# Start-up initialisation of the query and key stacks divided between GpSimd and VectorE, with the semaphores that announce it

A Trainium2 kernel in raw Bass, reviewed for correctness before it was run.

## The reference

~~~python
import numpy as np
import jax
import jax.numpy as jnp
def _softmax(x, axis=-1):
    return jax.nn.softmax(x, axis=axis)
def _gelu(x):
    return jax.nn.gelu(x, approximate=True)
def _silu(x):
    return jax.nn.silu(x)
def _sigmoid(x):
    return jax.nn.sigmoid(x)
def _layernorm(x, axis=-1, eps=1e-05):
    m = jnp.mean(x, axis=axis, keepdims=True)
    v = jnp.var(x, axis=axis, keepdims=True)
    return (x - m) / jnp.sqrt(v + eps)
def _scatter_add(tgt, idx, src, axis=0):
    return tgt.at[idx].add(src)
def _segment_sum(src, seg, n):
    return jax.ops.segment_sum(src, seg, n)
kernel_name = 'mk_seq_postln_d1_jaxref_r8_846206'
def setup_inputs(seed: int=0):
    np.random.seed(seed)
    _w = jnp.asarray
    def _L0_attn_setup():
        import jax, jax.numpy as jnp
        import numpy as np
        D_MODEL = 256
        N_HEADS = 16
        D_HEAD = D_MODEL // N_HEADS
        B, S = (2, 256)
        EPS = 1e-05
        def _mhsa(X, ln_g, ln_b, Wq, bq, Wk, bk, Wv, bv, Wo, bo):
            n_ctx = X.shape[-2]
            mu = jnp.mean(X, axis=-1, keepdims=True)
            var = jnp.mean(jnp.square(X - mu), axis=-1, keepdims=True)
            Xn = (X - mu) * jax.lax.rsqrt(var + EPS) * ln_g + ln_b
            def split_heads(t):
                return t.reshape(t.shape[:-1] + (N_HEADS, D_HEAD)).swapaxes(-2, -3)
            Q = split_heads(Xn @ Wq + bq)
            K = split_heads(Xn @ Wk + bk)
            V = split_heads(Xn @ Wv + bv)
            scores = jnp.einsum('bhqd,bhkd->bhqk', Q, K) / jnp.sqrt(jnp.float32(D_HEAD))
            causal = jnp.tril(jnp.ones((n_ctx, n_ctx), dtype=bool))
            scores = jnp.where(causal, scores, jnp.float32(-jnp.inf))
            A = jax.nn.softmax(scores, axis=-1)
            AV = jnp.einsum('bhqk,bhkd->bhqd', A, V)
            AV = AV.swapaxes(-2, -3).reshape(X.shape[:-1] + (D_MODEL,))
            return AV @ Wo + bo
        key = jax.random.key(seed)
        ks = jax.random.split(key, 10)
        sd = 1.0 / np.sqrt(D_MODEL)
        inp = {'X': jax.random.normal(ks[0], (B, S, D_MODEL), dtype=jnp.float32), 'ln_g': jnp.ones((D_MODEL,), jnp.float32), 'ln_b': jnp.zeros((D_MODEL,), jnp.float32), 'Wq': jax.random.uniform(ks[1], (D_MODEL, D_MODEL), jnp.float32, -sd, sd), 'bq': jax.random.uniform(ks[2], (D_MODEL,), jnp.float32, -sd, sd), 'Wk': jax.random.uniform(ks[3], (D_MODEL, D_MODEL), jnp.float32, -sd, sd), 'bk': jax.random.uniform(ks[4], (D_MODEL,), jnp.float32, -sd, sd), 'Wv': jax.random.uniform(ks[5], (D_MODEL, D_MODEL), jnp.float32, -sd, sd), 'bv': jax.random.uniform(ks[6], (D_MODEL,), jnp.float32, -sd, sd), 'Wo': jax.random.uniform(ks[7], (D_MODEL, D_MODEL), jnp.float32, -sd, sd), 'bo': jax.random.uniform(ks[8], (D_MODEL,), jnp.float32, -sd, sd)}
        return inp
    _L0_attn_in = _L0_attn_setup()
    def _L0_ffn_setup():
        import jax, jax.numpy as jnp
        import numpy as np
        B, S, D, K, R = (4, 256, 256, 8, 64)
        key = jax.random.key(seed)
        ks = jax.random.split(key, 7)
        x = jax.random.normal(ks[0], (B, S, D), dtype=jnp.float32)
        U = jax.random.normal(ks[1], (K, D, R), dtype=jnp.float32) * 0.02
        V = jax.random.normal(ks[2], (K, R, D), dtype=jnp.float32) * 0.02
        W1 = jax.random.normal(ks[3], (D, D), dtype=jnp.float32) * 0.02
        b1 = jnp.zeros((D,), dtype=jnp.float32)
        W2 = jax.random.normal(ks[4], (D, K), dtype=jnp.float32) * 0.02
        b2 = jnp.zeros((K,), dtype=jnp.float32)
        return {'x': x, 'U': U, 'V': V, 'W1': W1, 'b1': b1, 'W2': W2, 'b2': b2}
    _L0_ffn_in = _L0_ffn_setup()
    _d = {'L0_attn_X': _L0_attn_in['X'], 'L0_attn_ln_g': _L0_attn_in['ln_g'], 'L0_attn_ln_b': _L0_attn_in['ln_b'], 'L0_attn_Wq': _L0_attn_in['Wq'], 'L0_attn_bq': _L0_attn_in['bq'], 'L0_attn_Wk': _L0_attn_in['Wk'], 'L0_attn_bk': _L0_attn_in['bk'], 'L0_attn_Wv': _L0_attn_in['Wv'], 'L0_attn_bv': _L0_attn_in['bv'], 'L0_attn_Wo': _L0_attn_in['Wo'], 'L0_attn_bo': _L0_attn_in['bo'], 'L0_ffn_U': _L0_ffn_in['U'], 'L0_ffn_V': _L0_ffn_in['V'], 'L0_ffn_W1': _L0_ffn_in['W1'], 'L0_ffn_b1': _L0_ffn_in['b1'], 'L0_ffn_W2': _L0_ffn_in['W2'], 'L0_ffn_b2': _L0_ffn_in['b2']}
    _x0 = _d['L0_attn_X']
    _d['L0_attn_X'] = jax.random.normal(jax.random.fold_in(jax.random.key(seed), 1), (2, 1024, 256), dtype=_x0.dtype)
    del _x0
    return _d
def reference(L0_attn_X, L0_attn_ln_g, L0_attn_ln_b, L0_attn_Wq, L0_attn_bq, L0_attn_Wk, L0_attn_bk, L0_attn_Wv, L0_attn_bv, L0_attn_Wo, L0_attn_bo, L0_ffn_U, L0_ffn_V, L0_ffn_W1, L0_ffn_b1, L0_ffn_W2, L0_ffn_b2):
    def _L0_attn_ref(X, ln_g, ln_b, Wq, bq, Wk, bk, Wv, bv, Wo, bo):
        import jax, jax.numpy as jnp
        import numpy as np
        D_MODEL = 256
        N_HEADS = 16
        D_HEAD = D_MODEL // N_HEADS
        B, S = (2, 256)
        EPS = 1e-05
        def _mhsa(X, ln_g, ln_b, Wq, bq, Wk, bk, Wv, bv, Wo, bo):
            n_ctx = X.shape[-2]
            mu = jnp.mean(X, axis=-1, keepdims=True)
            var = jnp.mean(jnp.square(X - mu), axis=-1, keepdims=True)
            Xn = (X - mu) * jax.lax.rsqrt(var + EPS) * ln_g + ln_b
            def split_heads(t):
                return t.reshape(t.shape[:-1] + (N_HEADS, D_HEAD)).swapaxes(-2, -3)
            Q = split_heads(Xn @ Wq + bq)
            K = split_heads(Xn @ Wk + bk)
            V = split_heads(Xn @ Wv + bv)
            scores = jnp.einsum('bhqd,bhkd->bhqk', Q, K) / jnp.sqrt(jnp.float32(D_HEAD))
            causal = jnp.tril(jnp.ones((n_ctx, n_ctx), dtype=bool))
            scores = jnp.where(causal, scores, jnp.float32(-jnp.inf))
            A = jax.nn.softmax(scores, axis=-1)
            AV = jnp.einsum('bhqk,bhkd->bhqd', A, V)
            AV = AV.swapaxes(-2, -3).reshape(X.shape[:-1] + (D_MODEL,))
            return AV @ Wo + bo
        return _mhsa(X, ln_g, ln_b, Wq, bq, Wk, bk, Wv, bv, Wo, bo)
    def _L0_ffn_ref(x, U, V, W1, b1, W2, b2):
        import jax, jax.numpy as jnp
        import numpy as np
        B, S, D, K, R = (4, 256, 256, 8, 64)
        h = jax.nn.relu(jnp.einsum('bsd,de->bse', x, W1) + b1)
        alpha = jax.nn.softmax(jnp.einsum('bse,ek->bsk', h, W2) + b2, axis=-1)
        vx = jnp.einsum('krd,bsd->bskr', V, x)
        uvx = jnp.einsum('kdr,bskr->bskd', U, vx)
        out = jnp.einsum('bsk,bskd->bsd', alpha, uvx)
        return out
    x = L0_attn_X
    x = _layernorm(x + _L0_attn_ref(x, L0_attn_ln_g, L0_attn_ln_b, L0_attn_Wq, L0_attn_bq, L0_attn_Wk, L0_attn_bk, L0_attn_Wv, L0_attn_bv, L0_attn_Wo, L0_attn_bo), axis=-1)
    x = _layernorm(x + _L0_ffn_ref(x, L0_ffn_U, L0_ffn_V, L0_ffn_W1, L0_ffn_b1, L0_ffn_W2, L0_ffn_b2), axis=-1)
    return x
_drawn_inputs = setup_inputs
def setup_inputs(seed=0):
    import zlib
    import numpy as np
    out = dict(_drawn_inputs(seed))
    spreads = {'L0_attn_ln_g': (1.0, 0.6),
     'L0_attn_ln_b': (0.0, 0.1),
     'L0_ffn_b1': (0.0, 0.8),
     'L0_ffn_b2': (0.0, 0.8)}
    factors = {'L0_attn_Wq': 4.252,
     'L0_attn_bq': 8.0,
     'L0_attn_Wk': 4.257,
     'L0_attn_bk': 64.0,
     'L0_ffn_U': 3.13,
     'L0_ffn_V': 3.131,
     'L0_ffn_W1': 8.0,
     'L0_ffn_W2': 8.0,
     'L0_attn_bv': 2.737}
    for name, (base, spread) in spreads.items():
        noise = np.random.default_rng([zlib.crc32(name.encode()), seed]).standard_normal(out[name].shape)
        drawn = base * np.exp(spread * noise) if base else spread * noise
        out[name] = jnp.asarray(drawn.astype(out[name].dtype))
    for name, factor in factors.items():
        out[name] = (out[name] * factor).astype(out[name].dtype)
    return out
~~~

## The kernel before

This version passed the check below.

~~~python
from contextlib import ExitStack
import concourse.bass as bass
from concourse import mybir
ALU = mybir.AluOpType
ACT = mybir.ActivationFunctionType
AX = mybir.AxisListType
F32 = mybir.dt.float32
F32R = mybir.dt.float32r
BF16 = mybir.dt.bfloat16
I32 = mybir.dt.int32
P = 128
HEADS = 16
DH = 16
HPG = 4
VW = 32
CHUNK = 512
TPC = CHUNK // P
LN_EPS = 1e-5
MASKED = -1e30
RSQRT_MAGIC = float(0x5F3759DF)
RING = 3
STACKS = 3
PROBS = 3
PARTS = 3
HALF = PARTS * DH
def max_units(tiles):
    units = []
    for t in range(tiles):
        for k0 in range(0, (t + 1) * P, CHUNK):
            w = min(CHUNK, (t + 1) * P - k0)
            n = 4 if w == P else 2 if w == 2 * P else 1
            units += [(t, k0, w, tuple(range(j, j + n)), k0 + w == (t + 1) * P) for j in range(0, HPG, n)]
    return units
def score_steps(tiles):
    return [(c, kt, max(kt * P, c * CHUNK), kt == TPC * (c + 1) - 1)
            for c in range(tiles // TPC) for kt in range(TPC * (c + 1))]
def attention_order(b, groups, tiles, beside):
    units, steps = max_units(tiles), score_steps(tiles)
    U, ST = len(units), len(steps)
    per_chunk = [sum(u[0] // TPC == c for u in units) for c in range(tiles // TPC)]
    starts = [s for s in range(ST) if s == 0 or steps[s][0] != steps[s - 1][0]]
    order, issued, due = [], 0, []
    def issue_max(upto):
        nonlocal issued
        while issued < min(upto, groups * U):
            g, u = divmod(issued, U)
            order.append(("max", b, g, u))
            issued += 1
            c = units[u][0] // TPC
            if u == U - 1 or units[u + 1][0] // TPC != c:
                order.append(("split", b, g, c))
                due.append((issued + 3, g, c))
            while due and issued >= due[0][0]:
                order.append(("rows", b, *due.pop(0)[1:]))
    def target(k):
        first, second = per_chunk[0] + 6, U + 8
        if k < starts[1]:
            return first + (second - first) * k / starts[1]
        return second + (groups * U - second) * (k - starts[1]) / ((groups - 1) * ST - starts[1])
    issue_max(per_chunk[0] + 6)
    for k in range(groups * ST + 1):
        g, s = divmod(k, ST)
        for j in range(HPG):
            if k < groups * ST:
                if j == 0 and s in starts:
                    c = steps[s][0]
                    issue_max(g * U + sum(per_chunk[:c + 1]))
                    while due and (due[0][1], due[0][2]) <= (g, c):
                        order.append(("rows", b, *due.pop(0)[1:]))
                order.append(("score", b, g, s, j))
            issue_max(int(target(k + (j + 1) / HPG)))
            if k >= 2 and steps[(k - 2) % ST][3]:
                pg, pc = (k - 2) // ST, steps[(k - 2) % ST][0]
                if j == 1:
                    order.append(("drain", b, pg, pc))
                if j == 3:
                    order.append(("turn", b, pg, pc))
        if k:
            order.append(("value", b, *divmod(k - 1, ST)))
        order += beside.get(k, [])
    return order + [("drain", b, groups - 1, steps[-1][0]), ("turn", b, groups - 1, steps[-1][0])]
def program_order(batches, groups, tiles, parts):
    C = tiles // TPC
    ks, pairs = range(parts), range(0, tiles, 2)
    def chunk_tiles(c):
        return range(c * TPC, (c + 1) * TPC)
    def begin(b):
        o = []
        for c in range(C):
            o += [("xt", b, c, k) for k in ks]
            o += [("qk", b, m, c, w) for m in ks for w in range(2)]
            o.append(("stack", b, 0, c))
        return o + [("v", b, t) for t in pairs] + [("stack", b, g, c) for g in (1, 2) for c in range(C)]
    order = [("load", 0)] + [("ln1", 0, c) for c in range(C)]
    ST = len(score_steps(tiles))
    for b in range(batches):
        order += begin(b)
        last = (groups - 1) * ST
        beside = {
            last + 6: [("ot", b, 0, k) for k in ks] + [("r1", b, t) for t in pairs if t in chunk_tiles(0)] + [("ln2", b, 0)],
            last + 9: [("x1t", b, 0, k) for k in ks],
            last + 10: [("h", b, 0, k) for k in ks],
            last + 11: [("lg", b, 0)],
            last + 12: [("weigh", b, 0)],
        }
        for g in range(STACKS, groups):
            beside[(g - STACKS + 1) * ST] = [("stack", b, g, c) for c in range(C)]
        order += attention_order(b, groups, tiles, beside)
        order += [("ot", b, 1, k) for k in ks] + [("alpha", b, 0)]
        order += [("r1", b, t) for t in pairs if t in chunk_tiles(1)] + [("ln2", b, 1)]
        order += [("vx", b, 0), ("vx", b, 1), ("avt", b, 0), ("avt", b, 1)]
        order += [("x1t", b, 1, k) for k in ks] + [("h", b, 1, k) for k in ks] + [("lg", b, 1), ("weigh", b, 1)]
        if b + 1 < batches:
            order.append(("load", b + 1))
        order += [("vx", b, 2), ("u", b, 0), ("avt", b, 2), ("vx", b, 3), ("u", b, 1), ("alpha", b, 1)]
        for t in range(4, tiles + 2):
            order += [("vx", b, t)] * (t < tiles) + [("avt", b, t - 1)] * (t <= tiles) + [("u", b, t - 2)]
            if t == 6:
                order.append(("ln3", b, 0))
                order += [("ln1", b + 1, 0)] * (b + 1 < batches)
            if t == tiles - 1:
                order += [("ln1", b + 1, 1)] * (b + 1 < batches)
        order.append(("ln3", b, 1))
    return order
def block_kernel(nc, x, vecs, rows, wq, wk, wv, wo, w1, w2, vt, ut, out):
    NB, S, D = x.shape
    T = S // P
    C = S // CHUNK
    KC = D // P
    E = w2.shape[1]
    ER = vt.shape[1]
    RC = ER // P
    G = HEADS // HPG
    PAIRS = HPG // 2
    units, steps = max_units(T), score_steps(T)
    U, ST = len(units), len(steps)
    order = program_order(NB, G, T, KC)
    x_v = x.rearrange("b (t p) d -> b p t d", p=P)
    out_v = out.rearrange("b (t p) d -> b p t d", p=P)
    with ExitStack() as ctx:
        def sb(name, shape, dt=F32):
            return ctx.enter_context(nc.sbuf_tensor(name, shape, dt))
        def sem(name):
            return ctx.enter_context(nc.semaphore(name))
        w_qk = sb("w_qk", [P, KC, 2, D])
        w_v = sb("w_v", [P, KC, D])
        w_o = sb("w_o", [P, KC, D])
        w_1 = sb("w_1", [P, KC, D])
        w_2 = sb("w_2", [P, KC, E])
        v_t = sb("v_t", [P, KC, ER])
        u_t = sb("u_t", [P, RC, D])
        cols = sb("cols", [P, 5, KC])
        flat = sb("flat", [P, 2 * D + E])
        ident = sb("ident", [P, P])
        ident_b = sb("ident_b", [P, P], BF16)
        mask = sb("mask", [P, P], BF16)
        x_in = sb("x_in", [P, T, D])
        x1 = sb("x1", [P, T, D])
        qk = sb("qk", [P, 2, PARTS, C, KC, CHUNK])
        va = sb("va", [P, T, HEADS, VW])
        stq = [sb(f"stq{i}", [P, C, HPG, CHUNK], F32R) for i in range(STACKS)]
        stk = [sb(f"stk{i}", [P, C, PAIRS, CHUNK], F32R) for i in range(STACKS)]
        pr = [sb(f"pr{i}", [P, HPG, CHUNK]) for i in range(PROBS)]
        mx = sb("mx", [P, 2, 2, HPG, TPC])
        mhl = sb("mhl", [P, 2, 2, HPG, TPC], F32R)
        mrow = sb("mrow", [2 * HPG * TPC, 2, P], F32R)
        av_raw = sb("av_raw", [P, 2, CHUNK])
        rs = sb("rs", [P, TPC, HPG])
        st6 = sb("st6", [P, T, 6])
        mv = sb("mv", [P, T, 2])
        nv = sb("nv", [P, 4, TPC])
        rstd = sb("rstd", [P, T])
        lg = sb("lg", [P, C, TPC, E])
        le = sb("le", [P, C, TPC, E])
        sm = sb("sm", [P, C, TPC])
        alpha = sb("alpha", [P, C, TPC, E])
        qk_flat = qk[:].rearrange("p w r c m s -> p (w r c m s)")
        o_t, x1_t, h_t = (qk_flat[:, i * KC * S:(i + 1) * KC * S].rearrange("p (k s) -> p k s", k=KC) for i in range(3))
        xh, y = (pr[i][:].rearrange("p h (t d) -> p (h t) d", d=D) for i in range(2))
        o_sb = x1
        xt = pr[2][:].rearrange("p (c k) s -> p c k s", c=C)
        avx, avt = pr[2][:, 0:2, :], pr[2][:, 2:4, :]
        ps = ctx.enter_context(nc.psum_tensor("ps", [P, 8, CHUNK], F32))
        values_bank, turn_bank = ps[:, 6, :], ps[:, 7, :]
        s_cols = sem("s_cols")
        s_flat = sem("s_flat")
        s_w = {n: sem(f"s_w_{n}") for n in ("qk", "v", "o", "1", "2", "vt", "ut")}
        s_x = [sem(f"s_x{i}") for i in range(T // 2)]
        s_ident = sem("s_ident")
        s_mask = sem("s_mask")
        s_stack_init = sem("s_stack_init")
        s_ones = sem("s_ones")
        s_bo = sem("s_bo")
        s_dve = sem("s_dve")
        s_xh = sem("s_xh")
        s_act_full = sem("s_act_full")
        s_act_free = sem("s_act_free")
        s_dve_full = sem("s_dve_full")
        s_dve_free = sem("s_dve_free")
        s_high = sem("s_high")
        s_copied = sem("s_copied")
        s_stack = [[sem(f"s_stack{i}_{c}") for c in range(C)] for i in range(STACKS)]
        s_split = sem("s_split")
        s_turned = sem("s_turned")
        s_turn_free = sem("s_turn_free")
        s_rows = [sem(f"s_rows{i}") for i in range(2)]
        s_causal = sem("s_causal")
        s_value = sem("s_value")
        s_drain = sem("s_drain")
        s_x1 = sem("s_x1_done")
        s_logits = sem("s_logits")
        s_weighed = sem("s_weighed")
        s_y = sem("s_y")
        s_out = sem("s_out")
        def count(*kinds):
            return {ev: n + 1 for n, ev in enumerate(e for e in order if e[0] in kinds)}
        n_act = count("xt", "score", "ot", "x1t", "h", "avt")
        n_dve = count("qk", "v", "max", "r1", "lg", "vx", "u")
        n_high = count("qk")
        n_ln1, n_ln2, n_weigh = count("ln1"), count("ln2"), count("weigh")
        n_logits = count("lg")
        n_split, n_rows = count("split"), count("rows")
        n_turn = count("rows", "turn")
        n_value, n_drain = count("value"), count("drain")
        on_diagonal = [s for s, (c, kt, q0, _) in enumerate(steps) if q0 == kt * P]
        n_causal = {ev: n + 1 for n, ev in enumerate(e for e in order if e[0] == "value" and e[3] in on_diagonal)}
        LOADS = 16 * 3
        def act_bank(ev):
            return ps[:, RING + (n_act[ev] - 1) % RING, :]
        def dve_bank(ev):
            return ps[:, (n_dve[ev] - 1) % RING, :]
        def probs(b, g, s):
            return pr[(n_value["value", b, g, s] - 1) % PROBS]
        def stack_of(b, g):
            return (b * G + g) % STACKS
        def last_step(c):
            return [s for s in range(ST) if steps[s][0] == c][-1]
        def span(c):
            return slice(c * CHUNK, (c + 1) * CHUNK)
        def tile(t):
            return slice(t * P, (t + 1) * P)
        block = ctx.enter_context(nc.Block())
        @block.sync
        def _(sp):
            def weight(dst, src, name):
                sp.dma_start(dst, src.rearrange("(k p) n -> p k n", p=P)).then_inc(s_w[name], 16)
            for ev in order:
                kind, b = ev[:2]
                if kind == "load":
                    for i in range(T // 2):
                        if b and i == 0:
                            sp.wait_ge(s_x1, n_ln2["ln2", b - 1, C - 1])
                        sp.dma_start(x_in[:, 2 * i:2 * i + 2, :], x_v[b, :, 2 * i:2 * i + 2, :]).then_inc(s_x[i], 16)
                        if b == 0 and i == 1:
                            sp.dma_start(cols[:], vecs.rearrange("p (v k) -> p v k", v=5)).then_inc(s_cols, 16)
                            weight(w_qk[:, :, 0, :], wq, "qk")
                            weight(w_qk[:, :, 1, :], wk, "qk")
                    if b == 0:
                        sp.dma_start(flat[:], rows.partition_broadcast(P)).then_inc(s_flat, 16)
                        weight(w_v[:], wv, "v")
                if kind == "stack":
                    _, _, g, c = ev
                    sp.wait_ge(s_dve_free, n_dve["qk", b, KC - 1, c, 1])
                    sp.wait_ge(s_copied, n_high["qk", b, KC - 1, c, 1])
                    n = b * G + g
                    if n < STACKS:
                        sp.wait_ge(s_stack_init, 2 * (n + 1))
                    else:
                        sp.wait_ge(s_value, n_value["value", *divmod(n - STACKS, G), ST - 1])
                    loaded = s_stack[stack_of(b, g)][c]
                    sp.dma_start(stk[stack_of(b, g)][0:2 * HALF, c].bitcast(F32),
                                 qk[g * 2 * DH:(g + 1) * 2 * DH, 1, :, c]).then_inc(loaded, 16)
                    for i in range(2):
                        at = (2 * g + i) * DH
                        sp.dma_start(stq[stack_of(b, g)][i * HALF:(i + 1) * HALF, c, 2 * i:2 * i + 2].bitcast(F32),
                                     qk[at:at + DH, 0, :, c]).then_inc(loaded, 16)
                    if n == 0 and c == C - 1:
                        weight(w_o[:], wo, "o")
                        weight(w_1[:], w1, "1")
                        weight(w_2[:], w2, "2")
                        weight(v_t[:], vt, "vt")
                        weight(u_t[:], ut, "ut")
                if kind == "rows":
                    _, _, g, c = ev
                    sp.wait_ge(s_turn_free, n_turn[ev])
                    sp.dma_start(stq[stack_of(b, g)][2 * HALF:2 * HALF + 2, c].bitcast(F32),
                                 mrow[:, c, :].bitcast(F32)).then_inc(s_rows[c], 16)
                if kind == "ln3":
                    c = ev[2]
                    for i in range(c * TPC // 2, (c + 1) * TPC // 2):
                        sp.wait_ge(s_y, b * T + 2 * i + 2)
                        sp.dma_start(out_v[b, :, 2 * i:2 * i + 2, :], y[:, 2 * i:2 * i + 2, :]).then_inc(s_out, 16)
            sp.wait_ge(s_out, NB * 16 * (T // 2))
        @block.gpsimd
        def _(pool):
            pool.memset(ident[:], 0.0).then_inc(s_ident, 1)
            pool.wait_ge(s_ident, 1)
            pool.affine_select(out=ident[:], in_=ident[:], compare_op=ALU.not_equal, fill=1.0, base=0,
                               pattern=[[-1, P]], channel_multiplier=1).then_inc(s_ident, 1)
            pool.memset(ident_b[:], 0.0).then_inc(s_mask, 1)
            pool.memset(mask[:], 0.0).then_inc(s_mask, 1)
            pool.wait_ge(s_mask, 2)
            pool.affine_select(out=ident_b[:], in_=ident_b[:], compare_op=ALU.not_equal, fill=1.0, base=0,
                               pattern=[[-1, P]], channel_multiplier=1).then_inc(s_mask, 1)
            pool.affine_select(out=mask[:], in_=mask[:], compare_op=ALU.is_ge, fill=MASKED, base=0,
                               pattern=[[-1, P]], channel_multiplier=1).then_inc(s_mask, 1)
            pool.memset(va[:, :, :, DH:], 1.0).then_inc(s_ones, 1)
            for ev in order:
                kind, b = ev[:2]
                if kind == "ln1":
                    c = ev[2]
                    pool.wait_ge(s_flat, 16)
                    pool.wait_ge(s_xh, n_ln1[ev])
                    for t in range(c * TPC, (c + 1) * TPC):
                        pool.tensor_tensor(x_in[:, t, :], x_in[:, t, :], flat[:, D:2 * D], ALU.add).then_inc(s_bo, 1)
                if kind == "qk":
                    _, _, m, c, w = ev
                    pool.wait_ge(s_high, n_high[ev])
                    pool.tensor_copy(qk[:, w, 1 + w, c, m], qk[:, w, 0, c, m]).then_inc(s_copied, 1)
                if kind == "value" and ev in n_causal:
                    _, _, g, s = ev
                    q0 = steps[s][2]
                    blk = probs(b, g, s)[:, :, q0 % CHUNK:q0 % CHUNK + P]
                    pool.wait_ge(s_act_free, n_act["score", b, g, s, HPG - 1])
                    pool.affine_select(out=blk, in_=blk, compare_op=ALU.is_ge, fill=0.0, base=0,
                                       pattern=[[0, HPG], [1, P]], channel_multiplier=-1).then_inc(s_causal, 1)
        @block.scalar
        def _(act):
            act.wait_ge(s_cols, 16)
            for ev in order:
                kind, b = ev[:2]
                if kind in ("xt", "ot", "x1t", "h"):
                    _, _, c, k = ev
                    act.wait_ge(s_act_full, n_act[ev])
                    if kind == "xt":
                        ins = nc.scalar.activation(xt[:, c, k, :], act_bank(ev), ACT.Identity,
                                                   scale=cols[:, 0, k:k + 1], bias=cols[:, 1, k:k + 1])
                    elif kind == "h":
                        ins = nc.scalar.activation(h_t[:, k, span(c)], act_bank(ev), ACT.Relu, bias=cols[:, 4, k:k + 1])
                    else:
                        ins = nc.scalar.activation((o_t if kind == "ot" else x1_t)[:, k, span(c)], act_bank(ev), ACT.Copy)
                    ins.then_inc(s_act_free, 1)
                if kind == "qk":
                    _, _, m, c, w = ev
                    act.wait_ge(s_dve_full, n_dve[ev])
                    nc.scalar.activation(qk[:, w, 0, c, m].bitcast(F32R), dve_bank(ev),
                                         ACT.Identity, bias=cols[:, 2 + w, m:m + 1]).then_inc(s_high, 1)
                if kind == "score":
                    _, _, g, s, j = ev
                    c, kt, q0, _ = steps[s]
                    n = n_value["value", b, g, s]
                    if j == 0 and n > PROBS:
                        act.wait_ge(s_value, n - PROBS)
                    if j == 0 and b and g == 0 and s == 0:
                        act.wait_ge(s_out, b * 16 * (T // 2))
                    act.wait_ge(s_act_full, n_act[ev])
                    nc.scalar.activation(probs(b, g, s)[:, j, q0 - c * CHUNK:], act_bank(ev)[:, q0 - c * CHUNK:],
                                         ACT.Exp, scale=DH ** -0.5).then_inc(s_act_free, 1)
                if kind == "drain":
                    _, _, g, c = ev
                    act.wait_ge(s_value, n_value["value", b, g, last_step(c)])
                    n = n_drain[ev]
                    if n > 2:
                        before = [e for e in order if e[0] == "drain"][n - 3]
                        act.wait_ge(s_turned, n_turn["turn", *before[1:]])
                    nc.scalar.activation(av_raw[:, n % 2, :], values_bank, ACT.Copy).then_inc(s_drain, 1)
                if kind == "weigh":
                    c = ev[2]
                    act.wait_ge(s_logits, n_logits["lg", b, c])
                    nc.scalar.activation(le[:, c], lg[:, c], ACT.Exp).then_inc(s_weighed, 1)
                if kind == "avt":
                    t = ev[2]
                    act.wait_ge(s_act_full, n_act[ev])
                    if t >= 2:
                        act.wait_ge(s_dve_full, n_dve["u", b, t - 2])
                    nc.scalar.activation(avt[:, t % 2, :], act_bank(ev), ACT.Copy).then_inc(s_act_free, 1)
        @block.vector
        def _(dve):
            done = [0]
            def link(ins):
                done[0] += 1
                ins.then_inc(s_dve, 1)
                dve.wait_ge(s_dve, done[0])
            def make_rstd(c):
                v, i, yy, t = (nv[:, n, :] for n in range(4))
                link(nc.vector.tensor_scalar(v, mv[:, c * TPC:(c + 1) * TPC, 1], LN_EPS, None, ALU.add))
                link(nc.vector.tensor_scalar(i.bitcast(I32), v.bitcast(I32), 1, None, ALU.logical_shift_right))
                link(nc.vector.tensor_scalar(yy.bitcast(I32), i.bitcast(I32), -1.0, RSQRT_MAGIC, ALU.mult, ALU.add))
                for step in range(3):
                    link(nc.vector.tensor_tensor(t, yy, yy, ALU.mult))
                    link(nc.vector.scalar_tensor_tensor(i, t, -0.5, v, ALU.mult, ALU.mult))
                    dst = rstd[:, c * TPC:(c + 1) * TPC] if step == 2 else yy
                    link(nc.vector.scalar_tensor_tensor(dst, i, 1.5, yy, ALU.add, ALU.mult))
            def layer_norm(c, dst, src, sem_, each=False):
                ts = range(c * TPC, (c + 1) * TPC)
                for t in ts:
                    ins = nc.vector.bn_stats(st6[:, t, :], src[:, t, :])
                link(ins)
                for t in ts:
                    ins = nc.vector.bn_aggr(mv[:, t, :], st6[:, t, :])
                link(ins)
                make_rstd(c)
                for t in ts:
                    ins = nc.vector.tensor_scalar(dst[:, t, :], src[:, t, :], mv[:, t, 0:1], rstd[:, t:t + 1],
                                                  ALU.subtract, ALU.mult)
                    if each or t == ts[-1]:
                        ins.then_inc(sem_, 1)
            for i in range(STACKS):
                nc.vector.memset(stk[i][2 * HALF:2 * HALF + 2].bitcast(F32), -1.0).then_inc(s_stack_init, 1)
                nc.vector.memset(stq[i][0:2 * HALF].bitcast(F32), 0.0).then_inc(s_stack_init, 1)
            for ev in order:
                kind, b = ev[:2]
                if kind == "ln1":
                    c = ev[2]
                    for i in range(c * TPC // 2, (c + 1) * TPC // 2):
                        dve.wait_ge(s_x[i], 16 * (b + 1))
                    layer_norm(c, xh, x_in, s_xh)
                if kind == "qk":
                    _, _, m, c, w = ev
                    if n_high[ev] == 1:
                        dve.wait_ge(s_cols, 16)
                        dve.wait_ge(s_flat, 16)
                    dve.wait_ge(s_high, n_high[ev])
                    nc.vector.scalar_tensor_tensor(
                        qk[:, w, 2 - w, c, m].bitcast(F32R), dve_bank(ev), cols[:, 2 + w, m:m + 1],
                        qk[:, w, 0, c, m], ALU.add, ALU.subtract).then_inc(s_dve_free, 1)
                if kind == "v":
                    t = ev[2]
                    dve.wait_ge(s_dve_full, n_dve[ev])
                    nc.vector.tensor_tensor(
                        va[:, t:t + 2, :, 0:DH],
                        dve_bank(ev).rearrange("p (t h d) -> p t h d", t=2, h=HEADS),
                        flat[:, 0:D].rearrange("p (h d) -> p h d", h=HEADS).unsqueeze(1).to_broadcast([P, 2, HEADS, DH]),
                        ALU.add).then_inc(s_dve_free, 1)
                if kind == "max":
                    _, _, g, u = ev
                    t, k0, w, heads, _ = units[u]
                    dve.wait_ge(s_dve_full, n_dve[ev])
                    dst = mx[:, t // TPC, k0 // CHUNK, heads[0]:heads[-1] + 1, t % TPC]
                    src = dve_bank(ev)[:, 0:len(heads) * w].rearrange("p (h k) -> p h k", k=w)
                    nc.vector.tensor_reduce(dst, src, AX.X, ALU.max).then_inc(s_dve_free, 1)
                    last_max = n_dve[ev]
                if kind == "split":
                    _, _, g, c = ev
                    dve.wait_ge(s_dve_free, last_max)
                    whole = mx[:, c, 0]
                    if c:
                        link(nc.vector.tensor_tensor(whole, mx[:, c, 0], mx[:, c, 1], ALU.max))
                    if n_split[ev] > 2:
                        dve.wait_ge(s_turned, n_turn["rows", *divmod(b * G + g - 1, G), c])
                    link(nc.vector.tensor_copy(mhl[:, c, 0], whole))
                    nc.vector.tensor_tensor(mhl[:, c, 1], whole, mhl[:, c, 0].bitcast(F32),
                                            ALU.subtract).then_inc(s_split, 1)
                if kind == "rows":
                    _, _, g, c = ev
                    dve.wait_ge(s_turned, n_turn[ev])
                    if b * G + g:
                        dve.wait_ge(s_rows[c], 16 * (b * G + g))
                    nc.vector.tensor_copy(mrow[:, c, :], turn_bank[0:2 * HPG * TPC, 0:P]).then_inc(s_turn_free, 1)
                if kind == "turn":
                    _, _, g, c = ev
                    dve.wait_ge(s_turned, n_turn[ev])
                    o4 = turn_bank.rearrange("p (t h v) -> p t h v", t=TPC, h=HPG)
                    link(nc.vector.reciprocal(rs[:], o4[:, :, :, DH]))
                    nc.vector.tensor_tensor(
                        o_sb[:, c * TPC:(c + 1) * TPC, g * HPG * DH:(g + 1) * HPG * DH].rearrange(
                            "p t (h d) -> p t h d", h=HPG),
                        o4[:, :, :, 0:DH], rs[:].unsqueeze(3).to_broadcast([P, TPC, HPG, DH]),
                        ALU.mult).then_inc(s_turn_free, 1)
                if kind == "r1":
                    t = ev[2]
                    dve.wait_ge(s_dve_full, n_dve[ev])
                    dve.wait_ge(s_bo, b * T + t + 2)
                    nc.vector.tensor_tensor(x_in[:, t:t + 2, :], dve_bank(ev).rearrange("p (t d) -> p t d", t=2),
                                            x_in[:, t:t + 2, :], ALU.add).then_inc(s_dve_free, 1)
                    dve.wait_ge(s_dve_free, n_dve[ev])
                if kind == "ln2":
                    layer_norm(ev[2], x1, x_in, s_x1)
                if kind == "lg":
                    c = ev[2]
                    dve.wait_ge(s_dve_full, n_dve[ev])
                    b2 = flat[:, 2 * D:].unsqueeze(1).to_broadcast([P, TPC, E])
                    nc.vector.tensor_tensor(lg[:, c], dve_bank(ev)[:, 0:TPC * E].rearrange("p (t e) -> p t e", t=TPC), b2,
                                            ALU.add).then_inc(s_dve_free, 1)
                    dve.wait_ge(s_dve_free, n_dve[ev])
                    link(nc.vector.tensor_reduce(sm[:, c], lg[:, c], AX.X, ALU.max))
                    nc.vector.tensor_tensor(lg[:, c], lg[:, c], sm[:, c].unsqueeze(2).to_broadcast([P, TPC, E]),
                                            ALU.subtract).then_inc(s_logits, 1)
                if kind == "alpha":
                    c = ev[2]
                    dve.wait_ge(s_weighed, n_weigh["weigh", b, c])
                    link(nc.vector.tensor_reduce(sm[:, c], le[:, c], AX.X, ALU.add))
                    link(nc.vector.reciprocal(sm[:, c], sm[:, c]))
                    link(nc.vector.tensor_tensor(alpha[:, c], le[:, c], sm[:, c].unsqueeze(2).to_broadcast([P, TPC, E]),
                                                 ALU.mult))
                if kind == "vx":
                    t = ev[2]
                    dve.wait_ge(s_dve_full, n_dve[ev])
                    if t >= 2:
                        dve.wait_ge(s_act_full, n_act["avt", b, t - 2])
                    nc.vector.tensor_tensor(
                        avx[:, t % 2, :].rearrange("p (e r) -> p e r", e=E),
                        dve_bank(ev).rearrange("p (e r) -> p e r", e=E),
                        alpha[:, t // TPC, t % TPC, :].unsqueeze(2).to_broadcast([P, E, ER // E]),
                        ALU.mult).then_inc(s_dve_free, 1)
                if kind == "u":
                    t = ev[2]
                    dve.wait_ge(s_dve_full, n_dve[ev])
                    nc.vector.tensor_tensor(x1[:, t, :], dve_bank(ev)[:, 0:D], x1[:, t, :], ALU.add).then_inc(s_dve_free, 1)
                    last_sum = n_dve[ev]
                if kind == "ln3":
                    dve.wait_ge(s_dve_free, last_sum)
                    layer_norm(ev[2], y, x1, s_y, each=True)
        @block.tensor
        def _(pe):
            def take_act(ev):
                if n_act[ev] > RING:
                    pe.wait_ge(s_act_free, n_act[ev] - RING)
                return act_bank(ev)
            def take_dve(ev):
                if n_dve[ev] > RING:
                    pe.wait_ge(s_dve_free, n_dve[ev] - RING)
                return dve_bank(ev)
            def take_turn(ev):
                if n_turn[ev] > 1:
                    pe.wait_ge(s_turn_free, n_turn[ev] - 1)
            def weights(name, b, n=16):
                if b == 0:
                    pe.wait_ge(s_w[name], n)
            def turn(bank, src, c, k):
                for i in range(TPC):
                    last = nc.tensor.transpose(bank[:, tile(i)], src[:, c * TPC + i, tile(k)], ident[:])
                return last
            def product(out_, lhs, rhs, n):
                for k in range(n):
                    last = nc.tensor.matmul(out_, lhs(k), rhs(k), start=(k == 0), stop=(k == n - 1))
                return last
            pe.wait_ge(s_ident, 2)
            for ev in order:
                kind, b = ev[:2]
                if kind in ("xt", "ot", "x1t"):
                    _, _, c, k = ev
                    bank = take_act(ev)
                    if kind == "xt":
                        pe.wait_ge(s_xh, n_ln1["ln1", b, c])
                        src = xh
                    if kind == "ot":
                        pe.wait_ge(s_turn_free, n_turn["turn", b, G - 1, c])
                        src = o_sb
                    if kind == "x1t":
                        pe.wait_ge(s_x1, n_ln2["ln2", b, c])
                        src = x1
                    turn(bank, src, c, k).then_inc(s_act_full, 1)
                if kind == "qk":
                    _, _, m, c, w = ev
                    bank = take_dve(ev)
                    weights("qk", b, 32)
                    pe.wait_ge(s_act_free, n_act["xt", b, c, KC - 1])
                    product(bank, lambda k: w_qk[:, k, w, tile(m)], lambda k: xt[:, c, k, :], KC).then_inc(s_dve_full, 1)
                if kind == "v":
                    t = ev[2]
                    bank = take_dve(ev)
                    weights("v", b)
                    for i in range(2):
                        c, n = divmod(t + i, TPC)
                        last = product(bank[:, i * D:(i + 1) * D], lambda k: xt[:, c, k, tile(n)], lambda k: w_v[:, k, :], KC)
                    last.then_inc(s_dve_full, 1)
                if kind == "max":
                    _, _, g, u = ev
                    t, k0, w, heads, diagonal = units[u]
                    q, k = stq[stack_of(b, g)], stk[stack_of(b, g)]
                    if t % TPC == 0 and k0 == 0 and heads[0] == 0:
                        pe.wait_ge(s_stack[stack_of(b, g)][t // TPC], LOADS * ((b * G + g) // STACKS + 1))
                        if b == 0 and g == 0:
                            pe.wait_ge(s_mask, 4)
                    bank = take_dve(ev)
                    for i, j in enumerate(heads):
                        last = nc.tensor.matmul(bank[:, i * w:(i + 1) * w], q[0:2 * HALF, t // TPC, j, tile(t % TPC)],
                                                k[0:2 * HALF, k0 // CHUNK, j % 2, 0:w], start=True, stop=not diagonal)
                        if diagonal:
                            last = nc.tensor.matmul(bank[:, (i + 1) * w - P:(i + 1) * w], ident_b[:], mask[:],
                                                    start=False, stop=True)
                    last.then_inc(s_dve_full, 1)
                if kind == "rows":
                    _, _, g, c = ev
                    pe.wait_ge(s_split, n_split["split", b, g, c])
                    take_turn(ev)
                    nc.tensor.transpose(turn_bank[0:2 * HPG * TPC, 0:P],
                                        mhl[:, c].rearrange("p a h t -> p (a h t)").bitcast(F32),
                                        ident[:]).then_inc(s_turned, 1)
                if kind == "score":
                    _, _, g, s, j = ev
                    c, kt, q0, _ = steps[s]
                    if kt == 0 and j == 0:
                        pe.wait_ge(s_rows[c], 16 * (b * G + g + 1))
                    bank = take_act(ev)
                    nc.tensor.matmul(bank[:, q0 - c * CHUNK:], stk[stack_of(b, g)][0:2 * HALF + 2, kt // TPC, j % 2, tile(kt % TPC)],
                                     stq[stack_of(b, g)][0:2 * HALF + 2, c, j, q0 - c * CHUNK:],
                                     start=True, stop=True).then_inc(s_act_full, 1)
                if kind == "value":
                    _, _, g, s = ev
                    c, kt, q0, ends = steps[s]
                    if ev in n_causal:
                        pe.wait_ge(s_causal, n_causal[ev])
                    else:
                        pe.wait_ge(s_act_free, n_act["score", b, g, s, HPG - 1])
                    if n_value[ev] == 1:
                        pe.wait_ge(s_ones, 1)
                    if kt == 0:
                        pe.wait_ge(s_dve_free, n_dve["v", b, T - 2])
                        if n_drain["drain", b, g, c] > 1:
                            pe.wait_ge(s_drain, n_drain["drain", b, g, c] - 1)
                    for j in range(HPG):
                        last = nc.tensor.matmul(values_bank[j * VW:(j + 1) * VW, q0 - c * CHUNK:],
                                                va[:, kt, g * HPG + j, :], probs(b, g, s)[:, j, q0 - c * CHUNK:],
                                                start=(kt == 0), stop=ends)
                    last.then_inc(s_value, 1)
                if kind == "turn":
                    _, _, g, c = ev
                    n = n_drain["drain", b, g, c]
                    pe.wait_ge(s_drain, n)
                    take_turn(ev)
                    for i in range(TPC):
                        last = nc.tensor.transpose(turn_bank[:, tile(i)], av_raw[:, n % 2, tile(i)], ident[:])
                    last.then_inc(s_turned, 1)
                if kind == "r1":
                    t = ev[2]
                    bank = take_dve(ev)
                    weights("o", b)
                    pe.wait_ge(s_act_free, n_act["ot", b, t // TPC, KC - 1])
                    for i in range(2):
                        last = product(bank[:, i * D:(i + 1) * D], lambda k: o_t[:, k, tile(t + i)], lambda k: w_o[:, k, :], KC)
                    last.then_inc(s_dve_full, 1)
                if kind == "h":
                    _, _, c, m = ev
                    bank = take_act(ev)
                    weights("1", b)
                    pe.wait_ge(s_act_free, n_act["x1t", b, c, KC - 1])
                    product(bank, lambda k: w_1[:, k, tile(m)], lambda k: x1_t[:, k, span(c)], KC).then_inc(s_act_full, 1)
                if kind == "lg":
                    c = ev[2]
                    bank = take_dve(ev)
                    weights("2", b)
                    pe.wait_ge(s_act_free, n_act["h", b, c, KC - 1])
                    for i in range(TPC):
                        last = product(bank[:, i * E:(i + 1) * E], lambda k: h_t[:, k, tile(c * TPC + i)],
                                       lambda k: w_2[:, k, :], KC)
                    last.then_inc(s_dve_full, 1)
                if kind == "vx":
                    t = ev[2]
                    bank = take_dve(ev)
                    weights("vt", b)
                    product(bank, lambda k: x1_t[:, k, tile(t)], lambda k: v_t[:, k, :], KC).then_inc(s_dve_full, 1)
                if kind == "avt":
                    t = ev[2]
                    bank = take_act(ev)
                    pe.wait_ge(s_dve_free, n_dve["vx", b, t])
                    for r in range(RC):
                        last = nc.tensor.transpose(bank[:, tile(r)], avx[:, t % 2, tile(r)], ident[:])
                    last.then_inc(s_act_full, 1)
                if kind == "u":
                    t = ev[2]
                    bank = take_dve(ev)
                    weights("ut", b)
                    pe.wait_ge(s_act_free, n_act["avt", b, t])
                    product(bank[:, 0:D], lambda k: avt[:, t % 2, tile(k)], lambda k: u_t[:, k, :], RC).then_inc(s_dve_full, 1)
def kernel(**inputs):
    import numpy as np
    import concourse.bacc as bacc
    from concourse.bass_utils import run_bass_kernel_spmd
    a = {k: np.asarray(v) for k, v in inputs.items()}
    x = a["L0_attn_X"]
    D = x.shape[-1]
    n = D // P
    def by_pairs(v):
        return v.reshape(-1, HEADS // HPG, 2, n, DH).transpose(0, 3, 1, 2, 4).reshape(v.shape)
    def by_partition(v):
        return v.reshape(n, P).T
    vecs = np.concatenate([by_partition(v) for v in (
        a["L0_attn_ln_g"], a["L0_attn_ln_b"], by_pairs(a["L0_attn_bq"]), by_pairs(a["L0_attn_bk"]), a["L0_ffn_b1"])], axis=1)
    rows = np.concatenate([a["L0_attn_bv"], a["L0_attn_bo"], a["L0_ffn_b2"]])
    ins = {
        "x": x, "vecs": vecs, "rows": rows,
        "wq": by_pairs(a["L0_attn_Wq"]), "wk": by_pairs(a["L0_attn_Wk"]), "wv": a["L0_attn_Wv"], "wo": a["L0_attn_Wo"],
        "w1": a["L0_ffn_W1"], "w2": a["L0_ffn_W2"],
        "vt": a["L0_ffn_V"].transpose(2, 0, 1).reshape(D, -1),
        "ut": a["L0_ffn_U"].transpose(0, 2, 1).reshape(-1, D),
    }
    nc = bacc.Bacc("TRN2", target_bir_lowering=False, num_devices=1)
    arrays, args = {}, []
    for name, v in ins.items():
        v = np.ascontiguousarray(v)
        arrays[f"in_{name}"] = v
        args.append(nc.dram_tensor(f"in_{name}", v.shape, mybir.dt.from_np(v.dtype), kind="ExternalInput").ap())
    out = nc.dram_tensor("out_y", x.shape, mybir.dt.from_np(x.dtype), kind="ExternalOutput").ap()
    block_kernel(nc, *args, out)
    r = run_bass_kernel_spmd(nc, [arrays], core_ids=[0])
    return r.results[0]["out_y"]
~~~

## The change

The three query stacks `stq` need zeros in rows 0 to 95, and the three key stacks `stk` need -1 in rows 96 and 97, before attention starts. The change moves the large zero fills from VectorE to GpSimd, so that VectorE reaches the first layer norm sooner. The first stack is cleared early in the GpSimd program and the other two after the constants are built. `s_stack_init` now counts only the zero fills, and a new semaphore `s_minus` tells TensorE that the -1 rows are in place before the first score matmul.

~~~diff
--- before.py
+++ after.py
@@ -188,8 +188,9 @@
         s_x = [sem(f"s_x{i}") for i in range(T // 2)]
         s_ident = sem("s_ident")
         s_mask = sem("s_mask")
         s_stack_init = sem("s_stack_init")
+        s_minus = sem("s_minus")
         s_ones = sem("s_ones")
         s_bo = sem("s_bo")
         s_dve = sem("s_dve")
         s_xh = sem("s_xh")
@@ -263,9 +264,9 @@
                     sp.wait_ge(s_dve_free, n_dve["qk", b, KC - 1, c, 1])
                     sp.wait_ge(s_copied, n_high["qk", b, KC - 1, c, 1])
                     n = b * G + g
                     if n < STACKS:
-                        sp.wait_ge(s_stack_init, 2 * (n + 1))
+                        sp.wait_ge(s_stack_init, n + 1)
                     else:
                         sp.wait_ge(s_value, n_value["value", *divmod(n - STACKS, G), ST - 1])
                     loaded = s_stack[stack_of(b, g)][c]
                     sp.dma_start(stk[stack_of(b, g)][0:2 * HALF, c].bitcast(F32),
@@ -293,8 +294,9 @@
             sp.wait_ge(s_out, NB * 16 * (T // 2))
         @block.gpsimd
         def _(pool):
             pool.memset(ident[:], 0.0).then_inc(s_ident, 1)
+            pool.memset(stq[0][0:2 * HALF].bitcast(F32), 0.0).then_inc(s_stack_init, 1)
             pool.wait_ge(s_ident, 1)
             pool.affine_select(out=ident[:], in_=ident[:], compare_op=ALU.not_equal, fill=1.0, base=0,
                                pattern=[[-1, P]], channel_multiplier=1).then_inc(s_ident, 1)
             pool.memset(ident_b[:], 0.0).then_inc(s_mask, 1)
@@ -304,8 +306,10 @@
                                pattern=[[-1, P]], channel_multiplier=1).then_inc(s_mask, 1)
             pool.affine_select(out=mask[:], in_=mask[:], compare_op=ALU.is_ge, fill=MASKED, base=0,
                                pattern=[[-1, P]], channel_multiplier=1).then_inc(s_mask, 1)
             pool.memset(va[:, :, :, DH:], 1.0).then_inc(s_ones, 1)
+            for i in range(1, STACKS):
+                pool.memset(stq[i][0:2 * HALF].bitcast(F32), 0.0).then_inc(s_stack_init, 1)
             for ev in order:
                 kind, b = ev[:2]
                 if kind == "ln1":
                     c = ev[2]
@@ -405,10 +409,9 @@
                                                   ALU.subtract, ALU.mult)
                     if each or t == ts[-1]:
                         ins.then_inc(sem_, 1)
             for i in range(STACKS):
-                nc.vector.memset(stk[i][2 * HALF:2 * HALF + 2].bitcast(F32), -1.0).then_inc(s_stack_init, 1)
-                nc.vector.memset(stq[i][0:2 * HALF].bitcast(F32), 0.0).then_inc(s_stack_init, 1)
+                nc.vector.memset(stk[i][2 * HALF:2 * HALF + 2].bitcast(F32), -1.0).then_inc(s_minus, 1)
             for ev in order:
                 kind, b = ev[:2]
                 if kind == "ln1":
                     c = ev[2]
@@ -591,8 +594,10 @@
                 if kind == "score":
                     _, _, g, s, j = ev
                     c, kt, q0, _ = steps[s]
                     if kt == 0 and j == 0:
+                        if b == g == c == 0:
+                            pe.wait_ge(s_minus, STACKS)
                         pe.wait_ge(s_rows[c], 16 * (b * G + g + 1))
                     bank = take_act(ev)
                     nc.tensor.matmul(bank[:, q0 - c * CHUNK:], stk[stack_of(b, g)][0:2 * HALF + 2, kt // TPC, j % 2, tile(kt % TPC)],
                                      stq[stack_of(b, g)][0:2 * HALF + 2, c, j, q0 - c * CHUNK:],
~~~

## The check

The check is the build for the chip, then a run in the instruction-level simulator with its race detector on. The run must end, and the outputs must be finite and agree with the reference within bounds. The ways it can end:

A. it passes
B. a data race: two accesses to the same memory (SBUF, PSUM or DRAM) that nothing orders, a PSUM bank conflict among them
C. a semaphore race: a wait that different increments can meet, or an increment or clear that is not ordered with a wait and can change what the wait sees
D. deadlock or hang: instructions wait on each other for ever, whether the build finds the cycle, the simulator stops, or the run times out
E. NaN or inf turns up in an output or on the way
F. wrong values: finite, but they differ from the reference by more than the check allows
G. a read of memory that was never written or still holds another tile's data, or an access out of bounds
H. the build refuses the kernel: no space, an operand or instruction that the hardware rules do not allow, or a check of the builder such as low-precision accumulation
I. the chip stops the program with an error

## The review, before the run

**Zero rows of `stq`, against the stack DMAs.** GpSimd writes `stq[i][0:2 * HALF]`, and the SP DMAs then overwrite part of it. SP now runs `sp.wait_ge(s_stack_init, n + 1)` for n = 0, 1, 2. GpSimd clears stack 0 first, directly after `ident`, and stacks 1 and 2 in the loop `range(1, STACKS)`. The count therefore reaches 1, 2, 3 in stack order, and wait n+1 can only be met once memset n is complete.

All three increments come from one in-order engine. The kernel already uses partial waits on GpSimd counts in this way, with `s_bo` and `s_copied`. No VectorE increment of `s_stack_init` remains, so increments from two engines cannot mix.

**Zero rows of `stq`, against the matmuls.** The max matmul reads all of rows 0:96, including zeros that no DMA overwrites. The order runs from memset to `s_stack_init`, to the SP wait, to the DMA, to `s_stack[...]`, to the PE wait for `LOADS * (...)`. SP waits before the DMAs of both chunks, and PE waits at the first unit of each chunk. From n = 3 onward a stack is reused behind `s_value`; the DMAs rewrite the same blocks, so the zeros survive.

**-1 rows of `stk`.** VectorE writes `stk[i][96:98]`. The only reader is the score matmul, which takes `0:2 * HALF + 2`. The max matmul stops at row 96, so it does not need these rows.

Since `s_stack_init` no longer covers this write, `pe.wait_ge(s_minus, STACKS)` does. Its guard is `kt == 0 and j == 0` with `b == g == c == 0`, which is event `("score", 0, 0, 0, 0)`. `attention_order` emits that event at k = 0 before any other score, so every later score follows it on PE. Three memsets give three increments, the wait is for three, and all stacks are covered at once.

**`stk` DMAs beside the -1 memset.** They touch rows 0:96 against rows 96:98, so the bytes are disjoint. SP also waits for `s_dve_free` from a `qk` event, which VectorE issues after its memsets.

**The rows DMA.** It writes `stq` rows 96:98 after `s_turn_free`. These rows are disjoint from the GpSimd fill, and the write comes after the max phase of that chunk.

**Deadlock.** GpSimd's added memsets wait for nothing beyond `s_ident` 1 and `s_mask` 2, both raised by its own earlier instructions. VectorE's -1 memsets come first in its program and wait for nothing. The new PE wait therefore depends only on start-up work, and the SP wait has no path back to SP.

**Other start-up users of GpSimd.** `s_ident` still ends at 2 and `s_mask` at 4. `s_ones` is raised before the later fills. The `ln1` additions and `qk` copies may start later, but their consumers wait on `s_bo` and `s_copied`. VectorE starts `ln1` earlier, but still behind `s_x[i]`, and its `flat` and `cols` reads keep their waits.

**Legality.** The memset has SBUF output only, so GpSimd may do it. It starts at partition 0 with 96 partitions and a 4-D pattern, as the `va` memset already has. The bitcast to F32 over an F32R tensor is the form VectorE used on the same bytes. One more semaphore brings the total to around fifty, against the 256 on the core, of which some are reserved.

**Uninitialised reads.** All of `stq[0..2]` rows 0:96 and all of `stk[0..2]` rows 96:98 are still written, over every chunk and head.

**Numerics.** The stored values and the arithmetic are unchanged.

**Least trusted place.** The removal of the -1 rows from the `s_stack_init` chain deserves the least trust, because a score placed before the guarded one would not be behind the `s_minus` wait. The event order rules that out.

A 95%, B 1.5%, C 1%, D 0.5%, E 0.3%, F 0.4%, G 0.5%, H 0.7%, I 0.1%

Forecast: A

## The result

The version passed the check.

## An earlier try

An earlier version of this change failed with a data race:

~~~text
RaceCondition: Serialization hazard (Pool instruction with Q7 core 6 writing SBUF partitions 96-111 then Pool instruction with Q7 core 0 writing SBUF partitions 96-111): the earlier instruction is Pool instruction #12 and engine Pool is only synchronized with Pool instructions through #10 when the current instruction issues; two Q7 cores both reading, or both writing, the same 16 SBUF partitions at the same time can corrupt data and hang the Pool engine (seen on trn2 hardware). Make the Pool engine wait for the earlier instruction's completion before it issues the current one.
Earlier instruction:
I-230 :  PL TensorScalarAffineSelect out=[dt.bfloat16@mask_set:[[128, 128], [1, 128]]] in=[R[Pool_val_-246811958_231], dt.bfloat16@mask_set:[[128, 128], [1, 128]]] base=0 pattern=[[-1, 128]] channel_multiplier=1 compare_op=AluOpType.is_ge fill_value=nan  update:S[s_mask]++1
Current instruction:
I-234 :  PL Memset wait:S[s_stack_init]>=1 out=[dt.float32@stk0_set+196608:[[2048, 2], [1, 2048]]] mode=Const constant=3212836864  update:S[s_stack_init]++1
~~~

From that version to this one:

~~~diff
--- before.py
+++ after.py
@@ -189,6 +189,7 @@
         s_ident = sem("s_ident")
         s_mask = sem("s_mask")
         s_stack_init = sem("s_stack_init")
+        s_minus = sem("s_minus")
         s_ones = sem("s_ones")
         s_bo = sem("s_bo")
         s_dve = sem("s_dve")
@@ -264,7 +265,7 @@
                     sp.wait_ge(s_copied, n_high["qk", b, KC - 1, c, 1])
                     n = b * G + g
                     if n < STACKS:
-                        sp.wait_ge(s_stack_init, 2 * (n + 1))
+                        sp.wait_ge(s_stack_init, n + 1)
                     else:
                         sp.wait_ge(s_value, n_value["value", *divmod(n - STACKS, G), ST - 1])
                     loaded = s_stack[stack_of(b, g)][c]
@@ -305,15 +306,9 @@
                                pattern=[[-1, P]], channel_multiplier=1).then_inc(s_mask, 1)
             pool.affine_select(out=mask[:], in_=mask[:], compare_op=ALU.is_ge, fill=MASKED, base=0,
                                pattern=[[-1, P]], channel_multiplier=1).then_inc(s_mask, 1)
-            for i in range(STACKS):
-                if i:
-                    pool.memset(stq[i][0:2 * HALF].bitcast(F32), 0.0).then_inc(s_stack_init, 1)
-                pool.wait_ge(s_stack_init, 2 * i + 1)
-                pool.memset(stk[i][2 * HALF:2 * HALF + 2].bitcast(F32), -1.0).then_inc(s_stack_init, 1)
-                pool.wait_ge(s_stack_init, 2 * i + 2)
-                if i == 0:
-                    pool.memset(va[:, :, :, DH:], 1.0).then_inc(s_ones, 1)
-                    pool.wait_ge(s_ones, 1)
+            pool.memset(va[:, :, :, DH:], 1.0).then_inc(s_ones, 1)
+            for i in range(1, STACKS):
+                pool.memset(stq[i][0:2 * HALF].bitcast(F32), 0.0).then_inc(s_stack_init, 1)
             for ev in order:
                 kind, b = ev[:2]
                 if kind == "ln1":
@@ -414,6 +409,8 @@
                                                   ALU.subtract, ALU.mult)
                     if each or t == ts[-1]:
                         ins.then_inc(sem_, 1)
+            for i in range(STACKS):
+                nc.vector.memset(stk[i][2 * HALF:2 * HALF + 2].bitcast(F32), -1.0).then_inc(s_minus, 1)
             for ev in order:
                 kind, b = ev[:2]
                 if kind == "ln1":
@@ -598,6 +595,8 @@
                     _, _, g, s, j = ev
                     c, kt, q0, _ = steps[s]
                     if kt == 0 and j == 0:
+                        if b == g == c == 0:
+                            pe.wait_ge(s_minus, STACKS)
                         pe.wait_ge(s_rows[c], 16 * (b * G + g + 1))
                     bank = take_act(ev)
                     nc.tensor.matmul(bank[:, q0 - c * CHUNK:], stk[stack_of(b, g)][0:2 * HALF + 2, kt // TPC, j % 2, tile(kt % TPC)],
~~~

## Which parts matter

Each of these was run through the same check:

- the change without its part at lines 267 to 267 (from `sp.wait_ge(s_stack_init, 2 * (n + 1))`) of the kernel before: deadlocked ("DeadlockException: Deadlock detected! / simulate(): machine quiescent with 41 timeline(s) still parked — deadlock: /   core 0 I-1631: parked on SemWait { wait: SyncWait { sync_type: semaphore, id: 123, ant_name: Some("s_dve_full"), wait_mode: sem_ge_imm, wait_value: Some(30), wait_reg: None }, receive_overhead_ns: 7 }")
- the change without its part at lines 297 to 297 (from `pool.wait_ge(s_ident, 1)`) of the kernel before: read memory that it had not written, or went out of bounds ("RuntimeError: Attempt to read data for sbuf tensor stq0 (id: 22) accessed memory that's partially uninitialized")
- the change without its part at lines 409 to 410 (from `nc.vector.memset(stk[i][2 * HALF:2 * HALF + 2].bitcast(F32), -1.0).the`) of the kernel before: failed with a data race ("RaceCondition: Single-core race (core 0) / WRITE(stq0) without proper synchronization with prior op WRITE(stq0) which is Pool instruction #6, but this WRITE is only synchronized with Pool instructions through #4. / Prior Instruction I-219 :  PL Memset out=[dt.float32@stq0_set:[[4096, 96], [1, 4096]]] mode=Const constant=0  update:S[s_stack_init]++1")

## Why

**Zero fills of `stq` before the stack DMAs.** GpSimd clears `stq[0]` right after the memset of `ident`, then stacks 1 and 2 in `for i in range(1, STACKS)`. Each fill adds one to `s_stack_init`, so it ends at 3. SP waits for `n + 1`, that is 1, 2 and 3, in stack order.

The run that kept `2 * (n + 1)` deadlocked. There SP asks for 2, 4 and 6. The first is met, and the second, at `("stack", 0, 1, 0)`, never is.

In event order that stack event comes before the `rows` event of group 0, chunk 0, whose DMA SP must also issue. PE then reaches the first `score` and waits for `s_rows[0]` for ever.

The printed wait fits. There are 8 `qk` events, 4 `v` events and 17 `max` events (11 for chunk 0, plus 6) before the first score, 29 in all. The next `max` is number 30, and a timeline is parked on `s_dve_full` at 30. The message prints only one of 41 parked timelines, so SP's part is read from the code.

**Cover of `stq[0]`.** The max matmul reads all of `q[0:2 * HALF, ...]`, but the DMAs fill only two blocks of it. Without the added fill of `stq[0]` the run stopped with `stq0` "partially uninitialized". The wait for 1 did not protect it, because the fill of `stq[1]` can supply that count. A count says how many fills are done, and only their order in the GpSimd program says which.

**One writer for the zeros.** With VectorE's old pair of memsets left in, the run failed on two unordered writes of `stq0`, the earlier being the GpSimd memset. The second writer is not printed. VectorE's memset fits, since nothing orders it with GpSimd at start-up.

**The -1 rows.** The earlier try had GpSimd write `stk[i][2 * HALF:2 * HALF + 2]`, which starts at partition 96. The checker reported Q7 core 0 writing partitions 96-111 there, while core 6 could still be writing the same partitions for the `mask` `affine_select`. So it counts cores from the instruction's start partition.

The wait on `s_stack_init` in front of that memset covered the fill of `stq[0]`, not the `affine_select`: "only synchronized with Pool instructions through #10", with the earlier one at #12.

In the passing version VectorE writes these rows, and every GpSimd memset, select, add and copy starts at partition 0. By that same counting each core then stays on its own 16 partitions, and no wait is needed between the fills. The page "GPSIMD Engine Reference" of the Trainium skill states that consecutive Pool instructions are no barrier between the cores.

**Reader of the -1 rows.** Only the score matmul takes `0:2 * HALF + 2`. The first score in event order is group 0, chunk 0, and in front of it PE runs `pe.wait_ge(s_minus, STACKS)`. Three memsets meet it, and every later score follows on PE.

**Not settled.** A version without the `s_minus` wait was not run. VectorE's later `rows` copy already leads to `s_rows`, so whether the check would have refused that version is open. Clearing the stacks in another order, and the -1 memsets on GpSimd with a wait on `s_mask`, were also not run.

## On a chip

The pass shows that the checker, under its own mapping of Q7 cores to partitions, found no two cores on the same partitions without order; a run on a chip was not shown, so the mapping on silicon rests on the tool message, which reports the hazard as seen on trn2 hardware. Whether the move shortens the start-up was not shown either.

## The review in hindsight

The forecast was right. The deciding step was matching counts with order: "The count therefore reaches 1, 2, 3 in stack order, and wait n+1 can only be met once memset n is complete". The deadlock at the old wait values and the uninitialised read of `stq0` both show that the change depends on it. The check that only the score matmul reads rows 96 and 97, and that the guarded score is the first, was also sound.

There is one real gap. The review treated GpSimd as "one in-order engine" and used "It starts at partition 0 with 96 partitions" only as a point of legality. It never asked whether neighbouring Pool instructions could have different Q7 cores on the same partitions, and that was the hazard of the earlier try. The fact it noted in passing, the start at partition 0, which the other GpSimd instructions here share, is what closes that question under the checker's counting.

The "4-D pattern" is the slice as the code writes it; the printed memset has it merged to `[[4096, 96], [1, 4096]]`.

## What to carry to other kernels

When an initialisation moves to GpSimd, compare the start partition of each Pool instruction with that of every earlier one that Pool has not yet waited for, because a write that starts at partition 96 was reported as core 0 on partitions that core 6 may still be writing. When increments leave a semaphore, recompute every wait on it, and check that the order of the increments tells which buffer each count stands for. Remove the old writer in the same change, since two writes that nothing orders race.
